# A change to a kernel

A Trainium2 kernel in raw Bass. Each change is traced through the code before it is run; then its result is given, and at the end why.

## The inputs

From the reference program:

~~~python
kernel_name = 'mk_hybrid_d1_jaxref_r8_9e6b59'
~~~

The reference program's inputs, by name, type and shape:

~~~text
L0_attn_a_x: float32 [8, 256, 256]
L0_attn_a_w_qkv: float32 [256, 768]
L0_attn_a_w_out: float32 [256, 256]
L0_attn_a_q_gain: float32 [16]
L0_attn_b_key: float32 [2, 256, 256]
L0_attn_b_value: float32 [2, 256, 256]
L0_attn_b_Wqkv: float32 [768, 256]
L0_attn_b_Wproj: float32 [256, 256]
L0_attn_b_bproj: float32 [256]
L0_ffn_router_w: float32 [256, 64]
L0_ffn_router_bias: float32 [64]
L0_ffn_wg: float32 [64, 256, 64]
L0_ffn_wu: float32 [64, 256, 64]
L0_ffn_wd: float32 [64, 64, 256]
L0_ffn_swg: float32 [2, 256, 256]
L0_ffn_swu: float32 [2, 256, 256]
L0_ffn_swd: float32 [2, 256, 256]
~~~

## The kernel

This version passes the check below. Parts that the changes do not touch are left out, as marked.

~~~python
from contextlib import ExitStack
import numpy as np
import concourse.bass as bass
from concourse import mybir
F32 = mybir.dt.float32
BF16 = mybir.dt.bfloat16
I32 = mybir.dt.int32
U32 = mybir.dt.uint32
ALU = mybir.AluOpType
ACT = mybir.ActivationFunctionType
AX = mybir.AxisListType
P = 128
B, S, D = 8, 256, 256
# ... lines 14 to 18 left out
H, HD = 16, 16
# ... lines 20 to 24 left out
KR = len(TERMS) * HD
# ... lines 26 to 35 left out
EARLY = 6
class Signal:
    def __init__(self, sem, per_run):
        self.sem, self.per_run = sem, per_run
# ... lines 40 to 53 left out
def build(nc, t):
    with ExitStack() as ctx:
# ... lines 56 to 59 left out
        X = sb("X", [P, NT, D])
# ... lines 61 to 76 left out
        hot = sb("hot", [P, H])
# ... lines 78 to 85 left out
        weights = [sb(f"weights{r}", [P, 2048]) for r in range(2)]
        wqk = [w[:, 0:1024].rearrange("p (c n) -> p c n", c=KC) for w in weights]
        wv = [w[:, 1024:1536].rearrange("p (c n) -> p c n", c=KC) for w in weights]
        wo = [w[:, 1536:2048].rearrange("p (c n) -> p c n", c=KC) for w in weights]
# ... lines 90 to 103 left out
        v_all = big[:, 0:NT * D].rearrange("p (i h d) -> p i h d", i=NT, h=H)
# ... lines 105 to 107 left out
        arena = sb("arena", [P, 12288])
        qs = [arena[:, 4096 * i:4096 * i + 2048].bitcast(BF16).rearrange("p (h n) -> p h n", h=H) for i in range(3)]
        ks = [arena[:, 4096 * i + 2048:4096 * i + 4096].bitcast(BF16).rearrange("p (h n) -> p h n", h=H) for i in range(3)]
        cload = arena[:, 0:5 * P]
        gu_slot = [arena[:, 2048 * i:2048 * i + 2048] for i in range(4)] + [weights[0][:, :]]
        down_slot = [arena[:, 8192 + 1024 * i:9216 + 1024 * i] for i in range(4)] + [tables[:, :]]
        fixed_gu = [gu_slot[i // GROUP][:, 512 * (i % GROUP):512 * (i % GROUP) + 512].rearrange("p (t n) -> p t n", t=2) for i in range(FRING)]
        fixed_d = [down_slot[i // GROUP][:, 256 * (i % GROUP):256 * (i % GROUP) + 256] for i in range(FRING)]
        spill = sb("spill", [P, 3072])
        over_gu = [spill[:, 512 * i:512 * i + 512].rearrange("p (t n) -> p t n", t=2) for i in range(RING)]
        over_d = [spill[:, 2048 + 256 * i:2304 + 256 * i] for i in range(RING)]
        xpair = [big[:, 512 * i:512 * i + 512].rearrange("p (t d) -> p t d", t=2) for i in range(XRING)]
        gring = [spill[:, D * i:D * (i + 1)] for i in range(12)] + [tables[:, D * i:D * (i + 1)] for i in range(GRING - 12)]
        tmp = sb("tmp", [P, 8800])
        qr = [tmp[:, 0:1024], tmp[:, 1024:2048]]
        sq = tmp[:, 2048:3072]
        nrm = tmp[:, 3072:3328]
        rinv = tmp[:, 3328:3584]
        qf = [tmp[:, 3584:4608], tmp[:, 4608:5632]]
# ... lines 127 to 132 stand in the diff
        yrow = tmp[:, 7680:8192]
        yt = tmp[:, 8192:8704]
        ytb = [arena[:, 1024 + 512 * i:1536 + 512 * i] for i in range(2)]
        mx = tmp[:, 8704:8736].rearrange("p (t h) -> p t h", h=H)
        hide = sb("hide", [P, 2 * P], BF16)
        masked = sb("masked", [P, 2, 3 * P], BF16)
        rs = tmp[:, 8752:8760]
        rem = tmp[:, 8760:8776]
        nmx = [sb(f"nmx{i}", [P, GT])[:, :] for i in range(2)]
        place_prod = spill[:, 0:1024]
        lb = spill[:, 0:256]
        pairk = spill[:, 256:512].bitcast(BF16).rearrange("p (a n) -> p a n", a=GT)
        slotmap = spill[:, 1024:1280].rearrange("p (i e) -> p i e", i=GT)
        far = spill[:, 1280:1536].rearrange("p (i e) -> p i e", i=GT)
        old_at, new_at, moved, grown, limit = (spill[:, 1536 + 64 * k:1600 + 64 * k] for k in range(5))
        tiles = [spill[:, 1856:1920], spill[:, 1920:1984]]
        cmp = spill[:, 1984:2048]
        ends = [spill[:, 2048:2112], spill[:, 2112:2176]]
        msk = [spill[:, 2176 + 128 * i:2304 + 128 * i].bitcast(BF16) for i in range(2)]
# ... lines 152 to 179 left out
        ps = [ctx.enter_context(nc.psum_tensor(f"ps{i}", [P, 512], F32)) for i in range(8)]
# ... lines 181 to 192 left out
        p1_ready, res_ready, p2_ready, p3_ready = (signal(n, 8) for n in ("p1_ready", "res_ready", "p2_ready", "p3_ready"))
        parts_stored = [signal(f"parts_stored{i}", 16 * 8 * B // 2) for i in range(2)]
        stack_in = [signal(f"stack_in{i}", 16 * len(TERMS) * 2 * (3 if i < 2 else 2)) for i in range(3)]
        vb_ready, vpad = signal("vb_ready", 8), signal("vpad", 1)
        s1_done, mx_ready, mT_done = signal("s1_done", 128), signal("mx_ready", 128), signal("mT_done", 16)
        hi_ready, rem_ready, mid_ready, lo_ready = (signal(n, 16) for n in ("hi_ready", "rem_ready", "mid_ready", "lo_ready"))
        hide_ready = signal("hide_ready")
        neg_out, neg_spread = signal("neg_out", 16), signal("neg_spread", 16)
# ... lines 201 to 214 left out
        sd_done, sx_added = signal("sd_done", 8), signal("sx_added", 8)
# ... lines 216 to 247 left out
        pauses = [0]
        block = ctx.enter_context(nc.Block())
        barriers = {}
        def barrier(e, name):
            barriers[name] = barriers.get(name, 0) + 1
            e.drain().then_inc(phase_end.sem, 1)
            e.wait_ge(phase_end.sem, 3 * barriers[name])
        def down_bank(j, half):
            return ps[4 + j % 2 * 2 + half]
        def over_pair(m):
            return m // 2 + m % 2 * (FIXED // 2)
        def rows_of(table, s):
            first_row = (s // 2 if s % 2 == 0 else FIXED + over_pair(s // 2)) * 2 * P
            return table[first_row:first_row + 2 * P, :].rearrange("(t p) d -> p t d", p=P)
        def load_fixed(e, g):
            i, e0 = g % FSLOTS, 2 * GROUP * g
            gu = gu_slot[i].rearrange("p (e n) -> p e n", e=2 * GROUP)
            dn = down_slot[i].rearrange("p (m a n) -> p m a n", m=GROUP, a=2)
            e.dma_start(gu, t["we"][e0:e0 + 2 * GROUP, :, 0:4 * FF].rearrange("e p n -> p e n")).then_inc(fixed_in[i].sem, 16)
            down = t["we"][e0:e0 + 2 * GROUP, :, 4 * FF:].rearrange("(m t) (a f) n -> t a f m n", t=2, a=2)
# ... lines 268 to 275 stand in the diff
            return ps[7] if b >= TB else ps[b if r == 0 else 2 + b]
        def rank_bank(r, g):
            return ps[6] if g else ps[1 if r == 0 else 4]
        @block.sync
        def _(sp):
            source = {name: dst for dst, name in CONSTS}
            def load_x(q):
                sp.dma_start(X[:, q * NT // 4:(q + 1) * NT // 4, :], x_tiles[:, q * NT // 4:(q + 1) * NT // 4, :]).then_inc(x_in[q].sem, 16)
            load_x(0)
            for name in FIRST:
                sp.dma_start(source[name], t[name]).then_inc(consts_in.sem, 16)
            load_x(1)
            for name in SECOND:
                sp.dma_start(source[name], t[name]).then_inc(heads_in.sem, 16)
            load_x(2)
            load_x(3)
            sp.dma_start(cload, t["cload"][:, 2048:]).then_inc(cload_in.sem, 16)
            for dst, name in CONSTS:
                if name not in FIRST + SECOND + ("cload",):
                    sp.dma_start(dst, t[name]).then_inc(later_in.sem, 16)
            def clear_tiles(b):
                n = NTILE // B
                sp.dma_start(xd.rearrange("(p a) d -> p a d", a=NTILE)[:, bass.ds(b * n, n), :],
                             zero[:, :].rearrange("p (a d) -> p a d", a=1).broadcast_to([P, n, D])).then_inc(zeroed.sem, 16)
            sp.wait_ge(setup_done.sem, 2)
            for r in range(2):
                def store_parts(b):
# ... lines 303 to 309 stand in the diff
                        for n, term in enumerate(TERMS):
                            src = parts[b].rearrange("s q n -> (s q) n").rearrange("(d k h) n -> k d h n", d=HD, h=H)[term[side] * 2 + side]
                            sp.dma_start(dst[HD * n:HD * n + HD, :, :], src).then_inc(stack_in[b % 3].sem, 16)
                sp.wait_ge(*hot_ready(r, 1))
                for i in range(1, 3):
                    sp.dma_start(ks[i][KR:KM, :, :], ks[0][KR:KM, :, :]).then_inc(hot_ready.sem, 16)
                for b in range(B):
                    store_parts(b)
                    if b == 2:
                        sp.wait_ge(cast_done.sem, 1)
# ... lines 320 to 328 stand in the diff
                    if r == 0:
                        clear_tiles(b)
                if r == 0:
                    clear_tiles(0)
                    clear_tiles(1)
                def load_over(m):
                    i = m % RING
                    pv = sp.value_load(te[0:1, over_pair(m):over_pair(m) + 1], min_val=0, max_val=EMPTY)
                    for half, ev in enumerate((pv & (E - 1), (pv >> 7) & (E - 1))):
                        w = t["we"][bass.ds(ev, 1)].rearrange("e p n -> (e p) n")
                        sp.dma_start(over_gu[i][:, half, :], w[:, 0:4 * FF], cond=(pv & 127) < E).then_inc(over_in[i].sem, 16)
                        sp.dma_start(over_d[i][FF * half:FF * half + FF].rearrange("f (a n) -> f a n", a=2),
                                     w[:, 4 * FF:].rearrange("(a f) n -> f a n", a=2), cond=(pv & 127) < E).then_inc(over_in[i].sem, 16)
                sp.wait_ge(*s2_done(r, B * H))
                if r == 1:
                    sp.wait_ge(op1_done.sem, B)
                if r == 0:
                    sp.wait_ge(op_done.sem, B)
                for g in range(FSLOTS):
                    load_fixed(sp, g)
                if r == 0:
                    for b in range(B):
                        n = NTILE // B
                        sp.dma_start(yd.rearrange("(p a) d -> p a d", a=NTILE)[64:, b * n:b * n + n, :],
                                     zero[64:, :].rearrange("p (a d) -> p a d", a=1).broadcast_to([64, n, D])).then_inc(y_zeroed.sem, 16)
                sp.wait_ge(*te_ready(r, 1))
                for m in range(RING):
                    load_over(m)
                for m in range(RING, FIXED):
                    sp.wait_ge(*ed_done(r, 2 * (m - RING) + 2))
                    load_over(m)
                    done = m - RING
                    if done % GROUP == GROUP - 1 and done + FRING < FIXED:
                        load_fixed(sp, (done + 1 + FRING) // GROUP - 1)
            for i in range(0, NT, TB):
                sp.wait_ge(*g_used(1, (i + TB) * K))
                sp.dma_start(out_tiles[:, i:i + TB, :], X[:, i:i + TB, :]).then_inc(stored.sem, 16)
            sp.wait_ge(stored.sem, 16 * NT // TB)
        @block.gpsimd
        def _(pool):
# ... lines 369 to 374 left out
            for r in range(2):
                def mark_heads(i):
                    pool.tensor_copy(ks[i][KR:KM, :, :], hot[KR:KM, :].rearrange("p (h o) -> p h o", o=1).broadcast_to([KM - KR, H, S])
# ... lines 378 to 393 left out
                pool.wait_ge(*p3_ready(r, B))
                for i in range(3):
                    pool.memset(vb[i][:, :, :, HD:HD + 1], 1.0)
                    pool.memset(vb[i][:, :, :, HD + 1:VW], 0.0).then_inc(vpad.sem, 1)
                pool.wait_ge(vpad.sem, 1 + 3 * (r + 1))
                def copy_v(b):
# ... lines 400 to 403 left out
                    pool.tensor_copy(vb[b % 3][:, :, :, 0:HD], v_all[:, b * TB:(b + 1) * TB, :, :]).then_inc(vb_ready.sem, 1)
# ... lines 405 to 409 left out
                def split_maxima(b, q):
# ... lines 411 to 415 left out
                    pool.wait_ge(*mx_ready(r, b * H + 8 * q + 8))
# ... lines 417 to 419 left out
                    pool.tensor_tensor(left, m, hi, ALU.subtract).then_inc(rem_ready.sem, 1)
# ... lines 421 to 423 left out
                    pool.tensor_tensor(lo, left, mid, ALU.subtract).then_inc(lo_ready.sem, 1)
                def normal_rows(b):
# ... lines 426 to 429 left out
                    for i in range(b * TB, b * TB + TB):
                        pool.tensor_scalar(xn_all[:, i, :], X[:, i, :], mv[:, i, 0:1], rstd[:, i:i + 1],
                                           ALU.subtract, ALU.mult).then_inc(rp_ready.sem, 1)
# ... lines 433 to 435 left out
                for s in range(B + 1):
# ... lines 437 to 451 left out
                    if s == 0:
                        for i in range(2):
                            pool.wait_ge(*parts_stored[i](r, 128 * B // 2))
# ... lines 455 to 508 left out
        def _(pe):
            pe.wait_ge(consts_in.sem, 16 * len(FIRST))
            def late_in(run, b, half):
                pe.wait_ge(*sg_ready(run, 2 * b + half))
                for w, bank in ((swg, ps[4]), (swu, ps[5])):
                    for j in range(2):
                        ch = half * 2 + j
                        for c in range(KC):
                            mm = pe.matmul(bank[:, j * S:(j + 1) * S], w[:, c, ch * P:(ch + 1) * P],
                                           xnt_all[:, c, b * S:b * S + S], start=(c == 0), stop=(c == KC - 1))
                mm.then_inc(gu_done.sem, 1)
            def late_out(run, b):
                pe.wait_ge(*sg_ready(run, 2 * b + 2))
                pe.wait_ge(*sx_added(run, b))
                for tt in range(TB):
                    for ch in range(SC):
                        mm = pe.matmul(ps[6][:, tt * D:(tt + 1) * D], late_g[(b - EARLY) % 2][:, ch, tt * P:(tt + 1) * P],
                                       swd[:, ch, :], start=(ch == 0), stop=(ch == SC - 1))
                mm.then_inc(sd_done.sem, 1)
            for r in range(2):
                if r == 1:
                    barrier(pe, "pe")
                def scores(b, h):
# ... lines 532 to 539 stand in the diff
                        mm = pe.matmul(bank[:, at:at + keys], qs[i][0:KR, h, tt * P:(tt + 1) * P],
                                       ks[i][0:KR, h, 0:keys], start=True, stop=True)
                    mm.then_inc(s1_done.sem, 1)
                def project_step(s, i, has):
                    if has[0]:
                        pe.wait_ge(*xn_ready(r, s * 2 + 2))
                        pe.wait_ge(*xt_ready(r, s))
                        for tt in range(TB):
                            for c in range(KC):
                                mm = pe.transpose(ps[0][:, c * S + tt * P:c * S + tt * P + P],
                                                  xn[:, tt, c * P:(c + 1) * P], ident[:, :])
                        mm.then_inc(xT_done.sem, 1)
                    if has[1] and r == 0:
                        if isinstance(s, int) and s == 1:
                            pe.wait_ge(heads_in.sem, 16 * len(SECOND))
                        pe.wait_ge(sq_ready.sem, s)
                        pe.wait_ge(nrm_ready.sem, s - 1)
                        for c in range(2 * KC):
                            mm = pe.matmul(ps[4][32 * c:32 * c + 32, 0:S], headsum[:, :], sq[:, c * S:(c + 1) * S],
                                           start=True, stop=True)
# ... lines 560 to 570 left out
                    if has[1] and r == 0:
# ... lines 572 to 577 left out
                        if isinstance(s, int) and s == B:
# ... lines 579 to 581 left out
                            scores(0, 0)
                            scores(0, 1)
# ... lines 584 to 588 left out
                                               wv[r][:, c, :], start=(c == 0), stop=(c == KC - 1))
                        mm.then_inc(v_done.sem, 1)
                    if has[1] and r == 0:
                        pe.wait_ge(qn_ready.sem, s * 3)
                        pe.wait_ge(rope_ready.sem, (s - 1) * 2)
                        for side in range(2):
                            mm = pe.matmul(ps[6][:, side * S:(side + 1) * S], rotm[:, :],
                                           qf[1 - i][:, side * 512:side * 512 + S], start=True, stop=True)
                        mm.then_inc(rot_done.sem, 1)
                if r == 0:
                    pipeline(pe, B, 2, 2, project_step)
                    pe.wait_ge(rope_ready.sem, 2 * B)
                    pe.wait_ge(nrm_ready.sem, B)
                else:
                    late_in(0, EARLY, 0)
                    late_in(0, EARLY, 1)
                    late_out(0, EARLY)
                    for b in range(B):
                        if b in (2, 3):
                            late_in(0, EARLY + 1, b - 2)
# ... lines 609 to 616 stand in the diff
                        pe.wait_ge(*neg_spread(r, b * 2 + h // 8 + 1))
                    if h == 0 and b < 3:
                        pe.wait_ge(*hot_ready(r, 1 if b == 0 else 33))
                    if b == 0 and h == 0:
                        pe.wait_ge(*v_out(r, B))
                    pe.wait_ge(*exp_ready(r, b * H + h - 1))
                    bank = ps[2 + h % 2]
                    for kb in range(TB):
                        q0 = kb * P if causal(r) else 0
                        mm = pe.matmul(bank[:, kb * S:kb * S + S - q0], ks[i][0:KM, h, kb * P:(kb + 1) * P],
                                       qs[i][0:KM, h, q0:S], start=True, stop=not causal(r))
                        if causal(r):
                            mm = pe.matmul(bank[:, kb * S:kb * S + P], identb, mask_t, start=False, stop=True)
                    mm.then_inc(s2_done.sem, 1)
                def weigh(b, g, kb):
                    if kb == 0:
                        if g == 0:
                            pe.wait_ge(*vb_ready(r, b + 1))
                        pe.wait_ge(*exp_ready(r, b * H + 4 * g + 4))
# ... lines 636 to 707 left out
                for s in range(B + 2):
                    first, second, third = s < B, 1 <= s <= B, s >= 2
                    for h in range(H + 1):
                        if first and h < H and s * H + h >= early_scores:
                            scores(s, h)
                        if second and h < H:
# ... lines 714 to 730 left out
                        if s == B and h == 0 and r == 0:
                            pe.wait_ge(*mx_ready(r, B * H))
# ... lines 733 to 763 left out
                def shared_in(s, half):
# ... lines 765 to 768 left out
                    for w, bank in ((swg, ps[half]), (swu, ps[2 + half])):
                        for j in range(2):
                            ch = half * 2 + j
                            for c in range(KC):
                                mm = pe.matmul(bank[:, j * S:(j + 1) * S], w[:, c, ch * P:(ch + 1) * P],
                                               xnt_all[:, c, s * S:s * S + S], start=(c == 0), stop=(c == KC - 1))
                    mm.then_inc(gu_done.sem, 1)
                def shared_out(s):
                    pe.wait_ge(*sg_ready(r, s * 2 + 2))
                    pe.wait_ge(*sx_added(r, s))
                    for tt in range(TB):
                        for ch in range(SC):
                            mm = pe.matmul(ps[4][:, tt * D:(tt + 1) * D], sg[s % 2][ch // 2][:, ch % 2, tt * P:(tt + 1) * P],
                                           swd[:, ch, :], start=(ch == 0), stop=(ch == SC - 1))
                    mm.then_inc(sd_done.sem, 1)
                def name_turn():
                    pe.wait_ge(*tef_ready(r, 1))
                    pe.transpose(ps[6][0:1, 3 * P:4 * P], tef, ident[:, :]).then_inc(teT_done.sem, 1)
                shared_in(0, 0)
                turn_normal(2)
                turn_normal(3)
                if r == 1:
                    ranks(0)
                logits(1)
                shared_in(0, 1)
                turn_normal(4)
# ... lines 795 to 820 stand in the diff
                    for tt in range(2):
                        for c in range(KC):
                            mm = pe.transpose(ps[s % 2][:, c * 2 * P + tt * P:c * 2 * P + tt * P + P],
                                              xpair[s % XRING][:, tt, c * P:(c + 1) * P], ident[:, :])
                    mm.then_inc(eT_done.sem, 1)
                def gate_up(j):
                    m = j // 2
                    if j % 2 == 0:
                        pe.wait_ge(*fixed_in[m // GROUP % FSLOTS](r, 80 * (m // FRING + 1)))
                        w = fixed_gu[m % FRING]
                    else:
                        pe.wait_ge(*over_in[m % RING](r, 64 * (m // RING + 1)))
                        w = over_gu[m % RING]
                    pe.wait_ge(*ext_ready(r, j + 1))
                    pe.wait_ge(*eh_ready(r, j - 1))
                    for part in range(2):
                        for c in range(KC):
                            for tt in range(2):
                                mm = pe.matmul(ps[2 + j % 2][FF * tt:FF * tt + FF, part * P:(part + 1) * P],
                                               w[:, tt, c * 2 * FF + part * FF:c * 2 * FF + part * FF + FF],
# ... lines 841 to 852 left out
                pe.wait_ge(*sg_ready(r, 2 * EARLY))
                for s in range(0, PAIRS + 4, 2):
# ... lines 855 to 857 left out
                    if s == 4:
                        pe.wait_ge(*sx_added(r, EARLY))
# ... lines 860 to 868 left out
                if r == 1:
                    barrier(pe, "pe")
                    for b in range(EARLY, B):
# ... lines 872 to 875 left out
        def _(act):
            def copy(dst, src):
                return act.activation(dst, src, ACT.Copy)
# ... lines 879 to 887 left out
            for r in range(2):
                if r == 1:
                    barrier(act, "act")
                def project_step(s, i, has):
                    if has[0]:
                        act.wait_ge(*xT_done(r, s + 1))
                        act.wait_ge(*v_done(r, s))
                        copy(xt[:, :, :].rearrange("p c n -> p (c n)"), ps[0][:, :]).then_inc(xt_ready.sem, 1)
                    if has[1]:
                        act.wait_ge(rinv_ready.sem, s - 1)
                        act.wait_ge(ss_done.sem, s)
                        act.activation(nrm, ps[4][:, 0:S], ACT.Sqrt, bias=epsu).then_inc(nrm_ready.sem, 1)
                    if has[2]:
                        act.wait_ge(qf_ready.sem, s - 1)
                        first_part(s - 2, i, qf[i])
                    for side in range(2):
                        if has[0]:
                            if side == 0:
                                act.wait_ge(qn_ready.sem, max((s - 1) * 3, 0) if isinstance(s, int) else (s - 1) * 3)
                            act.wait_ge(*qk_done(r, s * 2 + side + 1))
                            copy(qr[i][:, side * 512:(side + 1) * 512], ps[1 + side][:, :]).then_inc(qk_raw.sem, 1)
                        if has[2] and side == 0:
                            second_part(s - 2, i)
                    if has[0]:
                        act.wait_ge(*qk_raw(r, s * 2 + 2))
                        act.wait_ge(ss_done.sem, s)
                        act.activation(sq, qr[i], ACT.Square).then_inc(sq_ready.sem, 1)
                        act.wait_ge(*v_done(r, s + 1))
# ... lines 916 to 925 stand in the diff
                def normal_rows(b):
                    act.wait_ge(bve_ready.sem, b + 1)
                    act.activation(bsd[:, :], bve[:, :], ACT.Sqrt).then_inc(bsd_ready.sem, 1)
                    act.wait_ge(brstd_ready.sem, 2 * (b + 1))
                    act.wait_ge(*xT_done(r, b))
                    for tt in range(TB):
                        act.activation(xn[:, tt, :], X[:, b * TB + tt, :], ACT.Identity, bias=bshift[:, tt:tt + 1],
                                       scale=brstd[:, tt:tt + 1]).then_inc(xn_ready.sem, 1)
                def keep_x(b):
                    act.wait_ge(*xT_done(r, b + 1))
                    act.wait_ge(*v_done(r, b))
                    copy(xt[:, :, :].rearrange("p c n -> p (c n)"), ps[0][:, :]).then_inc(xt_ready.sem, 1)
                def keep_qk(b):
                    act.wait_ge(*res_ready(r, max(b - 1, 0)))
                    for side in range(2):
                        act.wait_ge(*qk_done(r, b * 2 + side + 1))
                        act.activation(qr[b % 2][:, side * 512:(side + 1) * 512], ps[1 + side][:, :], ACT.Copy,
                                       scale=HD ** -0.5 if side == 0 else 1.0).then_inc(qk_raw.sem, 1)
                    act.wait_ge(*qk_raw(r, b * 2 + 2))
                def keep_v(b):
                    act.wait_ge(*v_done(r, b + 1))
                    copy(v_all[:, b * TB:b * TB + TB, :, :].rearrange("p t h d -> p (t h d)"), ps[3][:, :]).then_inc(v_out.sem, 1)
# ... lines 948 to 950 left out
                else:
                    late_tanh(0, EARLY, 0)
                    mark_heads(0)
                    late_tanh(0, EARLY, 1)
                    normal_rows(0)
                    keep_x(0)
                    for b in range(B):
# ... lines 958 to 960 left out
                        first_part(b, b % 2, qr[b % 2])
# ... lines 962 to 964 left out
                        if b in (1, 2):
                            late_tanh(0, EARLY + 1, b - 1)
                        second_part(b, b % 2)
                def take_turned(b):
                    act.wait_ge(yT_done.sem, b + 1)
                    act.wait_ge(op_done.sem, b)
                    copy(yt, ps[6][:, :]).then_inc(yt_ready.sem, 1)
                def take_maxima(b, q):
                    act.wait_ge(*mT_done(r, b * 2 + q + 1))
                    act.wait_ge(*neg_spread(r, b * 2 + q - 1))
                    copy(negmax[KR:KM, q, :], ps[7][KR:KM, 0:S]).then_inc(neg_out.sem, 1)
                def take_group(b, g):
                    act.wait_ge(*pv_done(r, b * 4 + g + 1))
                    act.wait_ge(*oT_done(r, b * 4 + g - 1))
                    if b == 0 and g == 0:
                        act.wait_ge(*parts_stored[1](r, 128 * B // 2))
                    copy(ot[g % 2], ps[4][:, g % 2 * S:g % 2 * S + S]).then_inc(ot_ready.sem, 1)
                def exponent(b, h):
                    act.wait_ge(*s2_done(r, b * H + h + 1))
# ... lines 984 to 987 left out
                def keep_turned(b):
                    act.wait_ge(*rT_done(r, b + 1))
                    copy(xnt_all[:, :, b * S:b * S + S], turn_bank(r, b)[:, :].rearrange("p (c n) -> p c n", c=KC)).then_inc(xnt_ready.sem, 1)
                for s in range(B + 2):
                    first, second, third = s < B, 1 <= s <= B, s >= 2
                    for h in range(H):
# ... lines 994 to 1007 left out
                if r == 1:
                    for b in range(B):
                        act.wait_ge(yT1_done.sem, b + 1)
                        act.wait_ge(op1_done.sem, max(b - 1, 0))
                        copy(ytb[b % 2], ps[b % 2][:, :]).then_inc(yt1_ready.sem, 1)
# ... lines 1013 to 1040 left out
                for s in range(3, EARLY):
                    shared_tanh(s, 0)
                    shared_tanh(s, 1)
                def keep_rows(j):
                    act.wait_ge(*eT_done(r, j + 1))
                    act.wait_ge(*egu_done(r, j - 3))
                    copy(xdt[j % 4].rearrange("p c n -> p (c n)"), ps[j % 2][:, :]).then_inc(ext_ready.sem, 1)
                def first_results(j):
                    act.wait_ge(*ed_done(r, j + 1))
                    act.wait_ge(*y_out[j % YRING](r, 16 * (j // YRING)))
                    copy(ypair[j % YRING][:, 0, :], down_bank(j, 0)[:, 0:D]).then_inc(ya_ready.sem, 1)
# ... lines 1052 to 1071 left out
                if r == 1:
                    barrier(act, "act")
                    for b in range(EARLY, B):
# ... lines 1075 to 1077 left out
        def _(dve):
# ... lines 1079 to 1100 left out
            def normalise(b, done):
                for tt in range(TB):
                    at = bass.ds(b * TB + tt, 1)
                    dve.tensor_scalar(xn[:, tt, :], X[:, at, :].rearrange("p a d -> p (a d)"),
                                      mv[:, at, 0:1].rearrange("p a o -> p (a o)"), rstd[:, at],
                                      ALU.subtract, ALU.mult).then_inc(done.sem, 1)
# ... lines 1107 to 1120 left out
                for tt in range(TB):
                    dve.bn_stats(bstats[:, tt, :], X[:, bass.ds(b * TB + tt, 1), :].rearrange("p a d -> p (a d)")).then_inc(bstat_done.sem, 1)
                dve.wait_ge(bstat_done.sem, (b + 1) * TB)
                settle()
                for tt in range(TB):
                    dve.bn_aggr(bmv[:, tt, :], bstats[:, tt, :]).then_inc(baggr_done.sem, 1)
                dve.wait_ge(baggr_done.sem, (b + 1) * TB)
                settle()
                dve.wait_ge(bsd_ready.sem, b)
                dve.tensor_scalar(bve[:, :], bmv[:, :, 1], EPS_LN, None, ALU.add).then_inc(bve_ready.sem, 1)
            def batch_scale(b):
                dve.wait_ge(bsd_ready.sem, b + 1)
                dve.wait_ge(*xn_ready(1, b * TB))
                dve.reciprocal(brstd[:, :], bsd[:, :]).then_inc(brstd_ready.sem, 1)
                dve.wait_ge(brstd_ready.sem, 2 * b + 1)
                settle()
                dve.scalar_tensor_tensor(out=bshift[:, :], in0=bmv[:, :, 0], scalar=-1.0, in1=brstd[:, :],
                                         op0=ALU.mult, op1=ALU.mult).then_inc(brstd_ready.sem, 1)
            def split_rest(b):
# ... lines 1140 to 1149 stand in the diff
                                         op0=ALU.add, op1=ALU.mult).then_inc(sga_ready.sem, 1)
                dve.wait_ge(*sga_ready(run, 2 * b + half + 1))
                settle()
                dve.scalar_tensor_tensor(out=late_g[(b - EARLY) % 2][:, 2 * half:2 * half + 2, :].rearrange("p c n -> p (c n)"),
                                         in0=late_th[half], scalar=0.5, in1=ps[5][:, :],
                                         op0=ALU.mult, op1=ALU.mult).then_inc(sg_ready.sem, 1)
            def late_add(run, b):
                dve.wait_ge(*sd_done(run, b + 1))
                xb = X[:, b * TB:b * TB + TB, :]
                dve.tensor_tensor(xb, xb, ps[6][:, :].rearrange("p (t d) -> p t d", t=TB), ALU.add).then_inc(sx_added.sem, 1)
                dve.wait_ge(*sx_added(run, b + 1))
            for r in range(2):
# ... lines 1162 to 1168 stand in the diff
                    if causal(r):
                        dve.wait_ge(*mx_ready(r, b * H + h - 1))
                        for tt in range(TB):
                            ins = dve.tensor_tensor_reduce(masked[:, h % 2, tt * P:tt * P + tt * P + P], bank[:, tt * P:tt * P + tt * P + P],
                                                           hide[:, P - tt * P:2 * P], -1.0, 3.0e38, ALU.add, ALU.min, mx[:, tt, h:h + 1])
                    else:
                        ins = dve.tensor_reduce(mx[:, 0:TB, h], bank[:, :].rearrange("p (t n) -> p t n", t=TB), AX.X, ALU.max, negate=True)
                    ins.then_inc(mx_ready.sem, 1)
                def project_step(s, i, has):
                    if has[0]:
                        dve.wait_ge(*xT_done(r, s))
                        if isinstance(s, int) and s in (0, 2):
                            dve.wait_ge(*rstd_ready(r, s // 2 + 1))
                        normalise(s, xn_ready)
                    if isinstance(s, int) and s == 0:
                        quarter_stats(1)
                    if isinstance(s, int) and s == 1:
                        quarter_stats(2)
                        quarter_stats(3)
# ... lines 1188 to 1192 left out
                    if has[2]:
# ... lines 1194 to 1202 left out
                        if isinstance(s, int) and s == B + 1:
                            maximum(0, 2)
                            maximum(0, 3)
# ... lines 1206 to 1209 left out
                    if has[2]:
                        n = s - 2
                        src, part = qf[i], pt[i]
                        dve.wait_ge(*p1_ready(r, n + 1))
                        dve.wait_ge(*p2_ready(r, n))
                        dve.wait_ge(*p3_ready(r, n))
                        dve.tensor_tensor(res, src, part[:, 0, :], ALU.subtract).then_inc(res_ready.sem, 1)
                        if isinstance(s, int) and s == B + 1:
                            maximum(0, 4)
                        dve.wait_ge(*p2_ready(r, n + 1))
                        dve.tensor_tensor(part[:, 2, :], res, part[:, 1, :], ALU.subtract).then_inc(p3_ready.sem, 1)
                    if has[1]:
                        raw, q = qr[1 - i], qf[1 - i]
# ... lines 1223 to 1230 left out
                    if isinstance(s, int) and s == B:
                        maximum(0, 0)
                        maximum(0, 1)
                if r == 0:
                    pipeline(dve, B, 2, 2, project_step)
                else:
                    late_gate(0, EARLY, 0)
                    for b in range(B):
                        combine(0, b, b % 2, range(0, 6))
                        if b >= 2:
                            split_rest(b - 2)
                        if b == 0:
                            late_gate(0, EARLY, 1)
                        if b == 1:
                            late_add(0, EARLY)
                        if b in (3, 4):
                            late_gate(0, EARLY + 1, b - 3)
                        if b == 5:
                            late_add(0, EARLY + 1)
                        combine(0, b, b % 2, range(6, TB * K))
                        batch_norm(b)
# ... lines 1252 to 1266 stand in the diff
                    dve.wait_ge(*oT_done(r, b * 4 + g + 1))
                    o4 = ps[6][:, 0:2 * P].rearrange("p (t j w) -> p t j w", t=TB, j=4)
                    rs3 = rs.rearrange("p (t j o) -> p t j o", t=TB, o=1)
                    dve.reciprocal(rs3, o4[:, :, :, HD:HD + 1]).then_inc(rs_ready.sem, 1)
                    dve.wait_ge(*rs_ready(r, b * 4 + g + 1))
                    if r == 0:
                        y4 = yrow.rearrange("p (t g j d) -> p t g j d", t=TB, g=4, j=4)[:, :, g, :, :]
                    else:
                        y4 = y_all.rearrange("p (b t) d -> p t b d", t=TB)[
                            :, :, (4 * g) % B:(4 * g) % B + 4, b * (2 * HD) + HD * (g // 2):b * (2 * HD) + HD * (g // 2) + HD]
                    dve.tensor_tensor(y4, o4[:, :, :, 0:HD], rs3.broadcast_to([P, TB, 4, HD]), ALU.mult).then_inc(y_ready.sem, 1)
                def add_out(s, added, out):
                    b = s - 1
                    xb = X[:, bass.ds(b * TB, TB), :]
                    dve.tensor_tensor(xb, xb, out[:, :].rearrange("p (t d) -> p t d", t=TB), ALU.add).then_inc(added.sem, 1)
                    dve.wait_ge(added.sem, s)
                    settle()
                    for tt in range(TB):
                        dve.bn_stats(stats[:, bass.ds(b * TB + tt, 1), :].rearrange("p a o -> p (a o)"),
# ... lines 1286 to 1339 left out
                def place(g):
# ... lines 1341 to 1351 left out
                    link(dve.tensor_tensor(grown, now, was, ALU.subtract))
                    link(dve.tensor_tensor_scan(end, one64, grown, 0.0 if g == 0 else ends[(g + 1) % 2][:, E - 1:E], ALU.mult, ALU.add))
                    link(dve.tensor_tensor(new_at, end, now, ALU.subtract))
                    link(dve.tensor_scalar(new_at, new_at, float(P), float((E - 1) * P), ALU.mult, ALU.add))
                    link(dve.tensor_tensor(moved, new_at, old_at, ALU.subtract))
# ... lines 1357 to 1371 left out
                for s in range(B + 2):
                    first, second, third = s < B, 1 <= s <= B, s >= 2
                    for h in range(H):
                        if first:
                            if s * H + h >= early_maxima:
                                maximum(s, h)
# ... lines 1378 to 1441 left out
                def add_shared(s):
# ... lines 1443 to 1445 left out
                    dve.tensor_tensor(xb, xb, ps[4][:, :].rearrange("p (t d) -> p t d", t=TB), ALU.add).then_inc(sx_added.sem, 1)
# ... lines 1447 to 1466 left out
                for s in range(4, EARLY):
                    shared_gate(s)
                    add_shared(s - 1)
                add_shared(EARLY - 1)
                dve.wait_ge(*ex_ready(r, GROUPS))
                def gated(j):
                    bank = ps[2 + j % 2]
                    dve.wait_ge(*eth_ready(r, j + 1))
                    dve.scalar_tensor_tensor(out=eg[j % 2], in0=eth[j % 2], scalar=1.0, in1=bank[:, 0:P],
# ... lines 1476 to 1478 left out
                    dve.scalar_tensor_tensor(out=eh[j % 4], in0=eg[j % 2], scalar=0.5, in1=bank[:, P:2 * P],
# ... lines 1480 to 1493 left out
                if r == 1:
                    barrier(dve, "dve")
                    late_gate(r, EARLY, 0)
                    combine(r, 0, 0)
                    late_gate(r, EARLY, 1)
                    combine(r, 1, 1)
                    late_add(r, EARLY)
                    late_gate(r, EARLY + 1, 0)
                    combine(r, 2, 0)
                    late_gate(r, EARLY + 1, 1)
                    combine(r, 3, 1)
                    late_add(r, EARLY + 1)
# ... lines 1506 to 1508 left out
EVEN_FIRST = list(range(0, H, 2)) + list(range(1, H, 2))
def constants():
    eye = np.eye(P, dtype=np.float32)
    cload = np.zeros((P, 2048 + 5 * P), np.float32)
    sel = cload[:, 0:2048].reshape(P, H, P)
    for part in range(3):
        for h in range(H):
# ... lines 1516 to 1519 left out
    half = HD // 2
    rotm = np.zeros((P, P), np.float32)
    for m in range(P):
        rotm[m + half if m % HD < half else m - half, m] = -1.0 if m % HD < half else 1.0
# ... lines 1524 to 1528 left out
    headsum[np.arange(P), np.arange(P) // HD] = 1.0
    headsel = np.zeros((P, 2 * KC, P), np.float32)
    for c in range(2 * KC):
        headsel[32 * c + np.arange(P) // HD, c, np.arange(P)] = 1.0
# ... lines 1533 to 1536 left out
def layout(v):
# ... lines 1538 to 1540 left out
    w = g["L0_attn_a_w_qkv"].reshape(D, 3, H, HD)[:, :, EVEN_FIRST, :].reshape(D, 3 * D)
    a["wqk0"], a["wv0"] = chunked(w[:, :2 * D]), chunked(w[:, 2 * D:])
    a["wo0"] = chunked(g["L0_attn_a_w_out"].reshape(H, HD, D)[EVEN_FIRST].reshape(D, D))
    a["gain"] = np.repeat(g["L0_attn_a_q_gain"][EVEN_FIRST], HD).reshape(KC, P).T
    w = g["L0_attn_b_Wqkv"].reshape(H, 3, HD, D).transpose(3, 1, 0, 2).reshape(D, 3 * D)
# ... lines 1546 to 1556 left out
def kernel(**inputs):
# ... lines 1558 to 1563 left out
    t["parts"] = nc.dram_tensor("parts", (B, 3, 2 * D, S), BF16, kind="Internal").ap()
# ... lines 1565 to 1569 left out
~~~

## The check

Each version is built for the chip and then run in the instruction-level simulator with its race detector on. The run must end, and the outputs must be finite and agree with the reference within bounds. A version can fail by a data race, a semaphore race, a deadlock, NaN or inf, wrong values, a read of memory that it has not written, or a refusal by the build. The simulator fills memory that was never written with NaN and refuses most reads of bytes that still belong to an earlier tile. The race detector takes semaphore waits and drains, with what follows from them, as order. Queue order serves between TensorE's matmuls and transposes, except in the row-tile case below; on another engine it does not order a compute instruction's write after an earlier compute instruction's read, whatever the distance. It also counts as data races, when nothing orders them, two engines on one PSUM bank and 32-partition quadrant, reads included; two matmuls from different row tiles of one tiling mode into one bank and quadrant; and two Pool instructions in which different Q7 cores both read or both write the same 16 partitions, the cores being counted from each operand's start partition. A wait on an engine's compute instruction covers its earlier compute instructions. Most reads of SBUF or PSUM bytes last written under another tensor's name are refused, padding included.

## Change 1, to the kernel above

~~~diff
--- before.py
+++ after.py
@@ -127,6 +127,8 @@
         res = tmp[:, 5632:6656]
         rt = tmp[:, 6656:7168]
         pt = [at.bitcast(BF16).rearrange("p (s n) -> p s n", s=3) for at in (arena[:, 8192:9728], tmp[:, 7168:8704])]
+        late_parts = weights[0][:, 0:1536].bitcast(BF16).rearrange("p (s n) -> p s n", s=3)
+        parts_of = [pt, (late_parts, pt[1])]
         prob = [tmp[:, 512 * i:512 * i + 512] for i in range(8)]
         vb = [tmp[:, 4096 + 1024 * i:5120 + 1024 * i].rearrange("p (t h w) -> p t h w", t=TB, h=H) for i in range(3)]
         ot = [tmp[:, 7168 + 256 * i:7424 + 256 * i] for i in range(2)]
@@ -268,8 +270,8 @@
             for half in range(2):
                 for a in range(2):
                     e.dma_start(dn[FF * half:FF * half + FF, :, a, :], down[half, a]).then_inc(fixed_in[i].sem, 16)
-        def score_bank(n):
-            return ps[(0, 1, 5)[n % 3]]
+        def score_bank(r, n):
+            return ps[4 + n % 4] if r == 1 and n < H else ps[(0, 1, 5)[n % 3]]
         def causal(r):
             return r == 0
         def turn_bank(r, b):
@@ -303,7 +305,7 @@
                     sp.wait_ge(*p3_ready(r, b + 1))
                     dst = parts[b].rearrange("s q n -> (s q) n").rearrange("(d k h) n -> h d k n", d=HD, h=8)
                     for h8 in range(8):
-                        sp.dma_start(dst[h8], pt[b % 2][HD * h8:HD * h8 + HD].rearrange("p s (c n) -> p (s c) n", c=4)
+                        sp.dma_start(dst[h8], parts_of[r][b % 2][HD * h8:HD * h8 + HD].rearrange("p s (c n) -> p (s c) n", c=4)
                                      ).then_inc(parts_stored[b % 2].sem, 16)
                 def load_stack(b):
                     for side, dst in ((0, qs[b % 3]), (1, ks[b % 3])):
@@ -320,9 +322,12 @@
                     if b in (2, 4):
                         sp.wait_ge(*parts_stored[b // 2 - 1](r, 128))
                         load_stack(b // 2 - 1)
+                    if b == 5 and r == 1:
+                        sp.wait_ge(*parts_stored[0](r, 256))
+                        load_stack(2)
                 for i in range(2):
                     sp.wait_ge(*parts_stored[i](r, 128 * B // 2))
-                for b in range(2, B):
+                for b in range(2 if r == 0 else 3, B):
                     if b >= 3:
                         sp.wait_ge(*s2_done(r, (b - 2) * H))
                     load_stack(b)
@@ -532,8 +537,8 @@
                     i, n = b % 3, b * H + h
                     if h == 0:
                         pe.wait_ge(*stack_in[i](r, 16 * len(TERMS) * 2 * (b // 3 + 1)))
-                    pe.wait_ge(*mx_ready(r, n - 2))
-                    bank = score_bank(n)
+                    pe.wait_ge(*mx_ready(r, n - 3 if r == 1 and n < H else n - 2))
+                    bank = score_bank(r, n)
                     for tt in range(TB):
                         keys = (tt + 1) * P if causal(r) else S
                         at = tt * P if causal(r) else tt * S
@@ -609,8 +614,15 @@
                         if b == 4:
                             late_out(0, EARLY + 1)
                         project_step(b, b % 2, (True, False))
+                        if b == 5:
+                            pe.wait_ge(*sx_added(0, B))
+                        if b in (5, 6):
+                            for h in range(4 * b - 20, 4 * b - 16):
+                                scores(0, h)
+                    for h in range(8, H):
+                        scores(0, h)
                     pe.wait_ge(*qk_raw(r, 2 * B))
-                early_scores = 2 if r == 0 else 0
+                early_scores = 2 if r == 0 else H
                 def probs(b, h):
                     i = b % 3
                     if h % 8 == 0:
@@ -795,26 +807,26 @@
                 ranks(1)
                 turn_normal(5)
                 logits(2)
+                shared_out(0)
                 shared_in(1, 0)
-                shared_out(0)
                 turn_normal(6)
                 shared_in(1, 1)
                 turn_normal(7)
                 ranks(2)
                 logits(3)
+                shared_out(1)
                 shared_in(2, 0)
-                shared_out(1)
                 shared_in(2, 1)
                 ranks(3)
+                shared_out(2)
                 shared_in(3, 0)
-                shared_out(2)
                 shared_in(3, 1)
                 name_turn()
+                shared_out(3)
                 for s in range(4, EARLY):
                     shared_in(s, 0)
-                    shared_out(s - 1)
                     shared_in(s, 1)
-                shared_out(EARLY - 1)
+                    shared_out(s)
                 def turn_rows(s):
                     pe.wait_ge(*xd_in[s % XRING](r, 16 * (s // XRING + 1)))
                     pe.wait_ge(*ext_ready(r, s - 1))
@@ -916,10 +928,10 @@
                         copy(v_all[:, bass.ds(s * TB, TB), :, :].rearrange("p t h d -> p (t h d)"), ps[3][:, :]).then_inc(v_out.sem, 1)
                 def first_part(n, k, src):
                     act.wait_ge(*parts_stored[k](r, (n - (k if not isinstance(n, int) else n % 2)) * 64))
-                    copy(pt[k][:, 0, :], src).then_inc(p1_ready.sem, 1)
+                    copy(parts_of[r][k][:, 0, :], src).then_inc(p1_ready.sem, 1)
                 def second_part(n, k):
                     act.wait_ge(*res_ready(r, n + 1))
-                    copy(pt[k][:, 1, :], res).then_inc(p2_ready.sem, 1)
+                    copy(parts_of[r][k][:, 1, :], res).then_inc(p2_ready.sem, 1)
                 def mark_heads(i):
                     copy(ks[i][KR:KM, :, :], hot[KR:KM, :].rearrange("p (h o) -> p h o", o=1).broadcast_to([KM - KR, H, S])
                          ).then_inc(hot_ready.sem, 1)
@@ -1140,10 +1152,10 @@
                 dve.wait_ge(*p1_ready(1, b + 1))
                 dve.wait_ge(*p2_ready(1, b))
                 dve.wait_ge(*p3_ready(1, b))
-                dve.tensor_tensor(res, qr[b % 2], pt[b % 2][:, 0, :], ALU.subtract).then_inc(res_ready.sem, 1)
+                dve.tensor_tensor(res, qr[b % 2], parts_of[1][b % 2][:, 0, :], ALU.subtract).then_inc(res_ready.sem, 1)
             def split_last(b):
                 dve.wait_ge(*p2_ready(1, b + 1))
-                dve.tensor_tensor(pt[b % 2][:, 2, :], res, pt[b % 2][:, 1, :], ALU.subtract).then_inc(p3_ready.sem, 1)
+                dve.tensor_tensor(parts_of[1][b % 2][:, 2, :], res, parts_of[1][b % 2][:, 1, :], ALU.subtract).then_inc(p3_ready.sem, 1)
             def late_gate(run, b, half):
                 dve.wait_ge(*sth_ready(run, 2 * b + half + 1))
                 dve.scalar_tensor_tensor(out=late_th[half], in0=late_th[half], scalar=1.0, in1=ps[4][:, :],
@@ -1162,7 +1174,7 @@
                 if r == 1:
                     barrier(dve, "dve")
                 def maximum(b, h):
-                    bank = score_bank(b * H + h)
+                    bank = score_bank(r, b * H + h)
                     dve.wait_ge(*s1_done(r, b * H + h + 1))
                     if b and h % 8 == 0:
                         dve.wait_ge(*rem_ready(r, 2 * b - 1 + h // 8))
@@ -1252,15 +1264,18 @@
                         batch_scale(b)
                         if b >= 2:
                             split_last(b - 2)
+                        if b >= 6:
+                            for h in range(4 * b - 24, 4 * b - 20):
+                                maximum(0, h)
                     split_rest(B - 2)
-                    maximum(0, 0)
-                    maximum(0, 1)
                     split_last(B - 2)
                     split_rest(B - 1)
-                    maximum(0, 2)
-                    maximum(0, 3)
+                    maximum(0, 8)
+                    maximum(0, 9)
                     split_last(B - 1)
-                early_maxima = 5 if r == 0 else 4
+                    for h in range(10, H):
+                        maximum(0, h)
+                early_maxima = 5 if r == 0 else H
                 def group(b, g):
                     if g == 0 and r == 0:
                         dve.wait_ge(yT_done.sem, b)
~~~

### Trace

1. Hunks in order.
 - `late_parts`, `parts_of`: run 1, even batches, moves the split parts from `arena` 8192:9728 to `weights[0]` 0:1536.
 - `score_bank(r, n)`: run 1, n < 16, uses ps[4..7] by n % 4.
 - `store_parts`: reads `parts_of[r]`.
 - SP: `load_stack(2)` moves to b == 5 in run 1; the later loop starts at 3.
 - `scores`: waits `mx_ready` for n-3 in the new case.
 - PE run 1: scores(0, 0..3) after project 5, 4..7 after project 6, 8..15 after the loop; `early_scores` becomes H.
 - PE shared expert: `shared_out` moves ahead of the next `shared_in`.
 - ACT `first_part`/`second_part`, DVE `split_rest`/`split_last`: `parts_of`.
 - DVE: maxima 0..3 at b = 6, 4..7 at b = 7, the rest after; `early_maxima` becomes H.

2. `late_parts`: 1536 fp32 columns bitcast give 3072 bf16, viewed as [P, 3, 1024], the shape of pt. Run 0 uses `weights[0]` as `gu_slot[4]`; PE reads it in `gate_up` before its run 1 barrier, and ACT writes only after its own. The next DMA into it is `load_fixed(sp, 4)`, after SP waits `parts_stored[i](r, 512)` for both. `wo[0]` is 1536:2048, untouched. Parts 0 and 1 are written by ACT and part 2 by DVE, under the same tensor name, before `p3_ready`. Closed.

3. Does early `load_stack(2)` overwrite or read too soon? `qs[2]` is `arena` 8192:10240, overlapping pt[0], which run 1 no longer uses. The wait is `parts_stored[0] >= 256`, with store 4 already issued at b = 4. Could store 4's increments fill it? `first_part(4)` waits (4 - 0) * 64 = 256 before `p1_ready`; `split_last(4)` follows, and SP's store 4 waits `p3_ready(5)`. So 256 holds before store 4 starts. `stack_in[2]` still takes b = 2 and b = 5, and the b = 3 load still waits `s2_done(r, 16)`. Closed.

4. Early scores against late expert work in ps[4], ps[5], ps[6]. At b = 5 PE waits `sx_added(0, 8)`, which `late_add(0, 7)` increments on DVE at b == 5. That follows `late_gate`, the reader of ps[4] and ps[5], which itself waited for the tanh. Cycle? DVE's `late_add` at b = 5 needs PE's `late_out` at b = 4, earlier in PE's program. Projection 5 needs `batch_norm(5)`, after that add, and not the new scores. Closed.

5. Score and maximum counts. scores(0, 3) waits mx 0; scores 4..7 need mx 1..4. DVE gives 0..3 at b = 6, after `batch_scale(6)`, which PE's projection 6 needs first. scores 8..11 need mx 5..8, which DVE's b = 7 supplies. scores(0, 12) needs 9, so maximum(0, 8), after `split_last(6)`. scores(0, 15) needs 12, so maximum(0, 11). Bank n % 4 was last used by n-4, whose maximum is number n-3; the wait is exact. No deadlock.

6. What uses ps[4..7] next? PE leaves the early block having waited only for mx_ready 12. Maxima 12, 13, 14 and 15 may still be reading ps[4], ps[5], ps[6] and ps[7].
 - ps[5]: scores(1, 1), n = 17, waits mx 15; maximum 13 is done.
 - ps[4]: the probability products need scores(1, 0) earlier, waiting mx 14; maximum 12 is done.
 - ps[6]: `oT` comes later still, after scores(1, 1) has waited mx 15, which covers maximum 14.

7. ps[7]: who writes it for maxima of batch 0? `take_maxima(b, q)` does `copy(negmax[KR:KM, q, :], ps[7][KR:KM, 0:S])` after `mT_done`, so PE writes the turned maxima there for q = 0 and q = 1. For q = 0 the feeding chain is Pool's `pool.wait_ge(*mx_ready(r, b * H + 8 * q + 8))`, which is mx 8, then hi, rem, mid and lo. That chain needs only maxima 0..7. maximum(0, 15) reads ps[n % 4 + 4] = ps[7] as number 16. In the old code scores used ps[0], ps[1], ps[5], so the turned maxima never met them.

8. Is there a printed wait that orders maximum(0, 15) before the q = 0 turn? probs(0, 0) at s = 1, h = 0 waits `neg_spread(r, 1)`, so the turn of q = 0 must precede it on PE. In pass s = 0 the scores are now skipped, since s * H + h < early_scores, and their mx waits go with them. scores(1, 0) waits only mx 14 and scores(1, 2) is the first to reach 16, after probs(0, 0). If Pool waits `parts_stored` first, that implies `split_last(7)`, which DVE issues before maxima 10..15, so it gives no cover. `neg_spread` for q = 0 covers q = 0 only.

9. The PE lines of the turn itself are left out. A wait there for mx 16 would close it; the printed chain has none. By the Trainium skill's PSUM page, a TensorE write and a VectorE read in one bank and quadrant at once collide, and there is no hardware arbitration. maximum(0, 15) reads all 128 partitions, so rows KR:KM share its quadrants.

10. `shared_out` moves. shared_out(0) waits `sg_ready(2)`, supplied from shared_in(0, 0) and (0, 1), both issued earlier, and `sx_added(0)`. In the tail, shared_out(s) waits `sx_added(s)`, which is add_shared(s-1); DVE does this after shared_gate(s), which depends on shared_in(s, 1). ps[4] is refilled only after the preceding add. No cycle appears in the printed lines.

11. Other banks: scores(1, 0) takes ps[1], last read by `keep_qk`; PE waits `qk_raw(r, 2 * B)`. `mx` columns 8704:8736 lie past pt[1]'s end at 8704. Those close.

12. Weighing: the relocated parts and early load are covered. What remains is ps[7]: the batch 0, q = 0 turn on PE against DVE's maximum(0, 15), with only mx 8 and mx 12 known to PE by printed waits. The forecast is a PSUM data race, tempered by the unseen turn lines.

Verdict before the run: it fails with a data race (chance of passing: 42 in 100).

### Result

The version failed with a data race.

~~~text
PsumBankConflict: PSUM bank conflict (core 0): PE WRITE(ps7) and the earlier DVE READ(ps7) both use PSUM bank 7, partitions 96-127, and nothing orders them: the earlier instruction is DVE instruction #1360 and engine PE is only synchronized with DVE instructions through #1356.
Prior Instruction I-21717 : DVE TensorReduce wait:S[s1_done]>=144 out=[dt.float32@tmp_set+8719:[[8800, 128], [16, 2]]] in=[dt.float32@ps7_set:[[512, 128], [256, 2], [1, 256]]] op=AluOpType.max axis=AxisListType.X negate=True  update:S[mx_ready]++1
Current Instruction I-13274 :  PE Matmult wait:S[neg_out]>=16 out=[dt.float32@ps7_set+49152:[[512, 24], [1, 128]]] in=[dt.bfloat16@cb_set:[[640, 128], [1, 128]], dt.bfloat16@mparts_set:[[96, 128], [1, 24]]] start_tensor_calc=True stop_tensor_calc=True tile_size=(128, 32) tile_position=(0, 96) 
~~~

## Trying a fix

Steps 8 and 9 found this: DVE #1360, waiting `s1_done` 144 = 128 + 16, is maximum(0, 15) of run 1; #1356 is maximum(0, 11), covered by `mx_ready` 12. PE's `mparts` turn must wait for all sixteen maxima.

~~~diff
--- before.py
+++ after.py
@@ -623,4 +623,5 @@
                         scores(0, h)
                     pe.wait_ge(*qk_raw(r, 2 * B))
+                    pe.wait_ge(*mx_ready(r, H))
                 early_scores = 2 if r == 0 else H
                 def probs(b, h):
~~~

The wait, 128 + 16 in run 1, orders every early maximum before any later PE write to ps[4] to ps[7]. All sixteen scores precede it, and DVE's remaining splits need only ACT and issued work, so no cycle appears. The moved `shared_out` calls remain a risk: in run 1 `rank_bank` also gives ps[4], and its reader and the DVE order are left out, so a hidden second fault is possible. Chance of passing: 82 in 100.

The patched version passed the check.

The pass confirms that wait 128 + 16 closes the reported conflict and that no cycle or second fault shows in the simulator; the patched version was not run on a chip. The patch cures the fault and keeps the whole change. It gives up the overlap of `scores(1, 0)`, which waited only for mx 14, with the last maxima. No other printed place needs mending. The `shared_out` moves were not tested alone.

## Why change 1 failed

The rule, from the message and the Trainium skill's PSUM page: two engines on one bank and quadrant need order, whatever addresses they touch. Before the change, run 1's scores used banks 0, 1 and 5, so they never met the turned maxima in ps[7]. The page measures corrupted reads and an error when such accesses overlap, so a chip could return wrong values; this version was not run there.

The trace in hindsight. The forecast was right. Step 8 decided it: scores(1, 0) waits only mx 14 and scores(1, 2) is the first to reach 16, after the q = 0 turn and probs(0, 0). Step 5's "scores(0, 15) needs 12, so maximum(0, 11)" holds as well. Steps 8 and 9 rested on the left-out PE lines of the turn; the message settles that they hold no wait reaching maximum 15. Step 6's closing of ps[4] and ps[6] leans partly on left-out lines; in the patched version the one wait before the loop covers both banks too.

To carry over. When work moves earlier onto other PSUM banks, list every later user of each bank and check which wait covers the last early read, especially where skipped loop trips took their waits away.
